# A change to a kernel

A Trainium2 kernel in raw Bass. Each change is traced through the code before it is run; then its result is given, and at the end why.

## The inputs

From the reference program:

~~~python
kernel_name = 'mk_seq_postln_d1_jaxref_r8_8e675a'
~~~

The reference program's inputs, by name, type and shape:

~~~text
L0_attn_x: float32 [4, 512, 256]
L0_attn_Wq: float32 [256, 256]
L0_attn_bq: float32 [256]
L0_attn_Wk: float32 [256, 256]
L0_attn_bk: float32 [256]
L0_attn_Wv: float32 [256, 256]
L0_attn_bv: float32 [256]
L0_attn_Wo: float32 [256, 256]
L0_attn_bo: float32 [256]
L0_ffn_w_gate: float32 [256, 8]
L0_ffn_w_gate_up: float32 [8, 256, 256]
L0_ffn_w_down: float32 [8, 128, 256]
L0_ffn_w_sh_gate_up: float32 [256, 1024]
L0_ffn_w_sh_down: float32 [512, 256]
~~~

## The kernel

This version passes the check below. Parts that the changes do not touch are left out, as marked.

~~~python
from contextlib import ExitStack
import numpy as np
import concourse.bass as bass
from concourse import mybir
F32 = mybir.dt.float32
F32R = mybir.dt.float32r
BF16 = mybir.dt.bfloat16
I32 = mybir.dt.int32
U32 = mybir.dt.uint32
ALU = mybir.AluOpType
ACT = mybir.ActivationFunctionType
AX = mybir.AxisListType
P = 128
NB, SEQ, D = 4, 512, 256
KD = D // P
NH, DH = 16, 16
HB = P // DH
NE, TOPK, IM, IS = 8, 2, 128, 512
CS = IS // P
TB = SEQ // P
T = NB * TB
TOK = NB * SEQ
NT = -(-((TOK * TOPK + NE * (P - 1)) // P) // 4) * 4
REG = TOK + P
SPARE = NE * REG
EPS_ATT, EPS_LN = 1e-6, 1e-5
AW = KD * 2 * D + KD * D + KD * D
WKV, WQ, WO = 0, KD * 2 * D, KD * 2 * D + KD * D
SH_GU = 0
SH_DN = SH_GU + KD * 2 * IS
EX = SH_DN + CS * D
EX_W = KD * 2 * IM + D
FW = EX + NE * EX_W
CHUNK = 512
NCH = FW // CHUNK
TAG = 2
HEAT = 12
DT = D + TAG
UNIT = 2
EARLY_B = 2
AHEAD = 2
RING = 4
WORDS = NT // RING + 1
WORD_TILES = RING + 2
NTW = (WORDS + 1) * RING
E_BITS = (NE - 1).bit_length()
C_ID, C_BLK = 0, P
C_HEAD = C_BLK + P
C_DEC = C_HEAD + HB
C_EPS = C_DEC + TB
C_IOTA = C_EPS + TB
C_TRI = C_IOTA + NE
C_TILE = C_TRI + P
C_TOK = C_TILE + NTW
C_FILL = C_TOK + T
NC_ = C_FILL + TAG
def build(nc, xT, x, watt, batt, bq, wffn, wgate, consts, out):
    x_scat = nc.dram_tensor("x_slots", [SPARE + P, DT], F32).ap()
    y_scat = nc.dram_tensor("y_pairs", [2 * TOK, D], F32).ap()
    ctx = ExitStack()
    with ctx:
        def sb(name, shape, dt=F32):
            return ctx.enter_context(nc.sbuf_tensor(name, shape, dt))
        def sem(name):
            return ctx.enter_context(nc.semaphore(name))
# ... lines 66 to 69 left out
        one_f = sb("one_f", [P, P], F32R)
        b_row = sb("b_row", [P, 3 * D], F32R)
        bq_sb = sb("bq_sb", [P, KD])
        wg_sb = sb("wg_sb", [P, KD, NE])
# ... lines 74 to 88 left out
        o_sb = sb("o_sb", [P, TB, DT])
        ot_hi = sb("ot_hi", [P, KD, SEQ], F32R)
        ot_lo = sb("ot_lo", [P, KD, SEQ], F32R)
        x1_t = sb("x1_t", [P, KD, SEQ])
        x1t_hi = sb("x1t_hi", [P, NB, KD, SEQ], F32R)
# ... lines 94 to 119 left out
        te_f = sb("te_f", [P, NTW])
        dst = sb("dst", [P, NT], U32)
        te_w = sb("te_w", [1, WORDS])
        te_i = sb("te_i", [1, WORDS], I32)
        b_raw = k_sb[:, 0:3, :].rearrange("p a d -> p (a d)")
        fill = sb("fill", [P, DT])
        sg, hf = xt_raw[:, 0], xt_raw[:, 1]
        hh_hi = xt_hi[:, :, :, :].rearrange("p a k n -> p (a k) n")
        hh_lo = xt_lo[:, :, :, :].rearrange("p a k n -> p (a k) n")
        def hh(b):
            if b % 2 == 0:
                return hh_hi, hh_lo
            return tuple(w[:, :].rearrange("p (c n) -> p c n", c=CS) for w in (wa_hi, wa_lo))
        xg = o_sb
        ey = x1_t[:, :, :].rearrange("p k (a n) -> p (k a) n", a=2)
        xe_hi, xe_lo = (o[:, 0, :].rearrange("p (a k n) -> p a k n", a=2, k=KD) for o in (ot_hi, ot_lo))
        he_hi, he_lo = (o[:, 1, 0:2 * IM].rearrange("p (a n) -> p a n", a=2) for o in (ot_hi, ot_lo))
        eg = q_t[:, 0, 0:2 * IM].rearrange("p (a n) -> p a n", a=2)
        eh = q_t[:, 1, 0:2 * IM].rearrange("p (a n) -> p a n", a=2)
        def homes(o):
            return o.rearrange("p (n i j d) -> p n i j d", n=1, i=UNIT, j=TOPK, d=D)
        free = [homes(k_sb[:, :, :].rearrange("p t d -> p (t d)")),
                homes(v_sb[:, :, :, :].rearrange("p t k n -> p (t k n)")[:, 0:TB * D]),
                homes(stage[:, :, :].rearrange("p a n -> p (a n)")),
                homes(x1_t[:, :, :].rearrange("p k n -> p (k n)")),
                homes(q_t[:, :, :].rearrange("p k n -> p (k n)")),
                homes(o_sb[:, :, :].rearrange("p t d -> p (t d)")[:, 0:TB * D])]
        n_pair = len(free)
        pair = [free[n % n_pair][:, 0] for n in range(T // UNIT)]
        ident = cst[:, C_ID:C_ID + P]
        blk = cst[:, C_BLK:C_BLK + P]
        headm = cst[:, C_HEAD:C_HEAD + HB]
        bank = [ctx.enter_context(nc.psum_tensor(f"bank{i}", [P, 512], F32)) for i in range(8)]
        lg_bank = bank[7][:, 0:TB * NE]
        def sum_bank(b, h):
            return bank[(4, 7)[h]] if b == NB - 1 else bank[5 + h]
        first_bank = [bank[n] for n in (0, 1, 4, 5)]
        def x1t_bank(b, m):
            return bank[(4, 6)[m]] if b == NB - 1 else bank[2 + m]
        names = """
            heat_ready b_cleared ones_ready bf_ready bias_in bias_ready cst_in small_in
            watt_in0 watt_in0b watt_in1 watt_in2 kvw_split qw_split ow_split
            xt_half_in xt_in0 xt_in1 xhi_half_out xlo_half_out xhi_ready xlo_first xlo_ready
            res_in0 res_in1 res_in2 res_in3 stage_in0 stage_in1 wf_split fill_made spare_in
            kv_mm kv_out q_mm q_out kvp_mm kvm_out num_mm o_out ot_mm ot_hi_out ot_lo_out
            y_mm r_out st_out mom_out nw_out nw_last_out x1_out
            x1t_mm x1f_out x1hi_out x1lo_out lg_mm lg_out
            hot_out gap_out exp_out wtop_out tags_out rank_mm base_out slots_out te_out rows_out pads_out pads_in
            scattered0 scattered1 scattered2 scattered3
            sgu_mm sg_out sh_out shh_out shl_out sdn_mm sres_out
            dst_out xt_e_mm xe_hi_out xe_lo_out egu_mm eg_out eh_out
            eht_mm he_hi_out he_lo_out ey_mm ey_out
            wy_out ysum_out add_out acc_out bn_out ln_out ln_last_out fin_out fin_last_out stored
            dve_chain pool_chain""".split()
        S = {n: sem(n) for n in names}
# ... lines 175 to 179 left out
        def rstd(g, link, h):
            va, y, m = nw[:, h, 0, :], nw[:, h, 1, :], nw[:, h, 3, :]
            link(g.tensor_scalar(va, mv[:, h, :, 1], EPS_LN, None, ALU.add),
                 g.tensor_scalar(m, mv[:, h, :, 0], -1.0, None, ALU.mult))
            link(g.tensor_tensor(y, va, power[:, h, :], ALU.pow))
            return g.tensor_tensor(m, m, y, ALU.mult)
        block = ctx.enter_context(nc.Block())
        @block.sync
        def _(sp):
            def load_xt(b):
                sp.dma_start(xt_raw[:, b % 2], xT[b].rearrange("p (k n) -> p k n", k=KD)).then_inc(xt_in[b % 2], 16)
            def load_res(b):
                sp.dma_start(x1[:, b * TB:(b + 1) * TB, 0:D], x[b].rearrange("(t p) d -> p t d", p=P)
                             ).then_inc(S[f"res_in{b}"], 16)
# ... lines 194 to 204 left out
            def load_chunk(i):
                if i >= 2:
                    sp.wait_ge(S["wf_split"], 2 * (i - 1))
                sp.dma_start(stage[:, i % 2, :], wffn[:, i * CHUNK:(i + 1) * CHUNK]).then_inc(stage_in[i % 2], 16)
# ... lines 209 to 228 left out
            for e in range(NE):
                pad = sp.value_load(pad_row[0:1, e:e + 1], min_val=0, max_val=SPARE - P)
                sp.dma_start(x_scat[bass.ds(pad, P), :], fill[:, :]).then_inc(S["pads_in"], 16)
            for b in range(NB):
                sp.wait_ge(S[f"scattered{b}"], 16 * TOPK * TB)
# ... lines 234 to 236 left out
            def load_tile(j, u):
                if j >= RING:
                    sp.wait_ge(S["xe_lo_out"], j - RING + 1)
                row = sp.value_load(row_i[0:1, RING - 1 + j:RING + j], min_val=0, max_val=SPARE)
                sp.dma_start(xg[:, u, :], x_scat[bass.ds(row, P), :]).then_inc(xg_in[u], 16)
            for j in range(NT):
                load_tile(j, j % RING)
            for u in range(RING):
                sp.wait_ge(ey_st[u], 16 * (NT // RING))
            for n in range(T // UNIT):
                if n >= n_pair:
# ... lines 248 to 262 left out
        def _(pe):
            mm = nc.tensor.matmul
            def split3(o, w_hi, w_lo, m_hi, m_lo, start, stop, **more):
                mm(o, w_hi, m_hi, start=start, stop=False, **more)
                mm(o, w_hi, m_lo, start=False, stop=False, **more)
                return mm(o, w_lo, m_hi, start=False, stop=stop, **more)
            def proj_kv(b, t):
# ... lines 270 to 277 left out
                for k in range(KD):
                    c = slice(t * P, (t + 1) * P)
                    w = slice(WKV + k * 2 * D, WKV + (k + 1) * 2 * D)
                    split3(o, xt_hi[:, b % 2, k, c], xt_lo[:, b % 2, k, c], wa_hi[:, w], wa_lo[:, w], k == 0, False)
                mm(o, one_f[:, :], b_row[:, 0:2 * D], start=False, stop=True).then_inc(S["kv_mm"], 1)
            def proj_q(b, ms=range(KD)):
                if b == 0:
# ... lines 285 to 296 left out
            def k_t_v(b):
                pe.wait_ge(S["kv_out"], TB * (b + 1))
                if b >= 1:
                    pe.wait_ge(S["ot_hi_out"], KD * (b - 1) + 1)
                    pe.wait_ge(S["ot_lo_out"], KD * (b - 1) + 1)
                for m in range(KD):
                    o = bank[4][:, m * (P + 1):(m + 1) * (P + 1)]
                    for t in range(TB):
                        last = mm(o, k_sb[:, t, m * P:(m + 1) * P], v_sb[:, t, m, :],
                                  start=(t == 0), stop=(t == TB - 1))
                last.then_inc(S["kvp_mm"], 1)
# ... lines 308 to 320 left out
            def o_transposed(b):
                if b >= 1:
                    pe.wait_ge(S["ot_lo_out"], KD * b)
                if b >= 2:
                    pe.wait_ge(S["lg_out"], b - 1)
                    pe.wait_ge(S["base_out"], b - 1)
                for t in range(TB):
                    pe.wait_ge(S["o_out"], TB * b + t + 1)
                    for m in range(KD):
                        last = nc.tensor.transpose(bank[(4, 7)[m]][:, t * P:(t + 1) * P],
                                                   o_sb[:, t, m * P:(m + 1) * P], ident)
                last.then_inc(S["ot_mm"], 1)
# ... lines 333 to 347 left out
            def x1_transposed(b):
                pe.wait_ge(S["x1_out"], TB * (b + 1))
                if b < NB - 2:
                    pe.wait_ge(S["q_out"], KD * (b + 3))
                for t in range(TB):
                    for m in range(KD):
                        last = nc.tensor.transpose(x1t_bank(b, m)[:, t * P:(t + 1) * P],
                                                   x1[:, b * TB + t, m * P:(m + 1) * P], ident)
                last.then_inc(S["x1t_mm"], 1)
            def router(b):
                pe.wait_ge(S["x1f_out"], KD * (b + 1))
                pe.wait_ge(S["ot_lo_out"], KD * min(b + 2, NB))
                if b >= 1:
                    pe.wait_ge(S["lg_out"], b)
                for t in range(TB):
                    for k in range(KD):
                        last = mm(lg_bank[:, t * NE:(t + 1) * NE], x1_t[:, k, t * P:(t + 1) * P], wg_sb[:, k, :],
                                  start=(k == 0), stop=(k == KD - 1))
                last.then_inc(S["lg_mm"], 1)
            def ranks(b):
                pe.wait_ge(S["hot_out"], b + 1)
                if b >= 2:
                    pe.wait_ge(S["r_out"], T)
                    pe.wait_ge(S["base_out"], b)
                o = bank[4 if b < 2 else 5][:, 0:(TB + 1) * NE]
                h = hot_m[:, b * TB * NE:(b + 1) * TB * NE]
                mm(o[:, 0:TB * NE], tri[:, :], h, start=True, stop=False, skip_group_check=True)
                for s in range(1, TB + 1):
                    last = mm(o[:, s * NE:], ones[:, :], h[:, 0:(TB + 1 - s) * NE], start=False, stop=(s == TB),
                              skip_group_check=True)
                last.then_inc(S["rank_mm"], 1)
            def shared_gu(b, c, part=None):
                i = b * CS + c
                if c == 0:
                    pe.wait_ge(S["x1hi_out"], KD * (b + 1))
                    pe.wait_ge(S["x1lo_out"], KD * (b + 1))
                if i >= 2:
                    pe.wait_ge(S["sh_out"], i - 1)
                for g in range(2) if part is None else (part,):
                    o = bank[2 * (i % 2) + g][:, :]
                    for k in range(KD):
                        w = slice(SH_GU + k * 2 * IS + g * IS + c * P, SH_GU + k * 2 * IS + g * IS + (c + 1) * P)
                        last = split3(o, wf_hi[:, w], wf_lo[:, w], x1t_hi[:, b, k, :], x1t_lo[:, b, k, :],
                                      k == 0, k == KD - 1)
                if part != 0:
                    last.then_inc(S["sgu_mm"], 1)
            def shared_dn(b, h):
                pe.wait_ge(S["shh_out"], CS * (b + 1))
                pe.wait_ge(S["shl_out"], CS * (b + 1))
                if b in (1, 2):
                    pe.wait_ge(S["sres_out"], 2 * (b - 1) + h + 1)
                m_hi, m_lo = hh(b)
                for t in (2 * h, 2 * h + 1):
# ... lines 401 to 407 left out
            def first_kv():
                def product(t, k):
                    mm(first_bank[t][:, :], xt_raw[:, 0, k, t * P:(t + 1) * P],
                       wa_raw[:, WKV + k * 2 * D:WKV + (k + 1) * 2 * D], start=(k == 0), stop=False)
                def bias(t):
                    mm(first_bank[t][:, :], one_f[:, :], b_row[:, 0:2 * D], start=False, stop=True
                       ).then_inc(S["kv_mm"], 1)
                pe.wait_ge(S["xt_half_in"], 16)
# ... lines 416 to 485 left out
            shared_gu(1, 2)
            ranks(NB - 1)
            shared_gu(1, 3)
            pe.wait_ge(S["base_out"], NB)
            shared_dn(0, 0)
            shared_dn(0, 1)
            shared_gu(2, 0)
            shared_dn(1, 0)
            shared_dn(1, 1)
            shared_gu(2, 1)
            def e_transposed(j, u, rounds):
                pe.wait_ge(xg_in[u], 16 * rounds)
                o = bank[(4, 7)[u % 2]]
                for k in range(KD):
                    last = nc.tensor.transpose(o[:, k * P:(k + 1) * P], xg[:, u, k * P:(k + 1) * P], ident)
                last.then_inc(S["xt_e_mm"], 1)
            def experts_of(q):
                word = pe.value_load(te_i[0:1, bass.ds(q, 1)], min_val=0, max_val=(1 << (E_BITS * WORD_TILES)) - 1)
                return [(word >> (E_BITS * n)) & (NE - 1) for n in range(WORD_TILES)]
            ex_hi, ex_lo = (o[:, EX:].rearrange("p (e n) -> p e n", e=NE) for o in (wf_hi, wf_lo))
            def e_gate_up(j, u, e):
                pe.wait_ge(S["xe_lo_out"], j + 1)
                o = bank[u % 2][:, 0:2 * IM]
                for k in range(KD):
                    n = slice(k * 2 * IM, (k + 1) * 2 * IM)
                    last = split3(o, xe_hi[:, u % 2, k, :], xe_lo[:, u % 2, k, :], ex_hi[:, bass.ds(e, 1), n],
                                  ex_lo[:, bass.ds(e, 1), n], k == 0, k == KD - 1)
                last.then_inc(S["egu_mm"], 1)
            def e_h_transposed(j, u):
                pe.wait_ge(S["eh_out"], j + 1)
                nc.tensor.transpose(bank[2 + u % 2][:, 0:P], eh[:, u % 2, :], ident).then_inc(S["eht_mm"], 1)
            def e_down(j, u, e):
                pe.wait_ge(S["he_lo_out"], j + 1)
                split3(bank[5 + u % 2][:, 0:D], he_hi[:, u % 2, :], he_lo[:, u % 2, :],
                       ex_hi[:, bass.ds(e, 1), KD * 2 * IM:], ex_lo[:, bass.ds(e, 1), KD * 2 * IM:],
                       True, True).then_inc(S["ey_mm"], 1)
            pe.wait_ge(S["te_out"], 1)
            pe.wait_ge(S["wf_split"], 2 * NCH)
            expert0, expert1, expert2 = experts_of(0)[RING - 1:]
            e_transposed(0, 0, 1)
            e_transposed(1, 1, 1)
            pe.wait_ge(S["sh_out"], EARLY_B * CS + AHEAD)
            e_gate_up(0, 0, expert0)
            e_transposed(2, 2, 1)
            e_gate_up(1, 1, expert1)
            e_h_transposed(0, 0)
            e_transposed(3, 3, 1)
            e_gate_up(2, 2, expert2)
            e_h_transposed(1, 1)
            pe.wait_ge(S["sres_out"], EARLY_B * 2)
            e_down(0, 0, expert0)
            for i in range(NT // RING - 1):
                experts = experts_of(i + 1)
                for v in range(RING):
                    s = i * RING + (v + 2)
                    e_transposed(s + 2, v, i + 2)
                    e_gate_up(s + 1, (v + 3) % RING, experts[v + 2])
                    e_h_transposed(s, (v + 2) % RING)
                    e_down(s - 1, (v + 1) % RING, experts[v])
            experts = experts_of(WORDS - 1)
            for s in range(NT - 2, NT + 1):
                if s + 1 < NT:
                    e_gate_up(s + 1, (s + 1) % RING, experts[s - NT + RING])
                if s < NT:
                    e_h_transposed(s, s % RING)
                e_down(s - 1, (s - 1) % RING, experts[s - NT + 2])
            pe.wait_ge(S["he_lo_out"], NT)
            for c in range(AHEAD, CS):
                shared_gu(2, c)
            for c in range(CS - 1):
                shared_gu(3, c)
            pe.wait_ge(S["ey_out"], NT)
            shared_dn(2, 0)
            shared_gu(3, CS - 1)
# ... lines 560 to 563 left out
        def _(act):
            copy, activation = nc.scalar.copy, nc.scalar.activation
            HS = SEQ // 2
            def load_half(h, into):
                act.dma_start(xt_raw[:, 0, :, h * HS:(h + 1) * HS],
                              xT[0].rearrange("p (k n) -> p k n", k=KD)[:, :, h * HS:(h + 1) * HS]).then_inc(into, 16)
# ... lines 570 to 575 left out
            def split_x_hi(b):
                act.wait_ge(xt_in[b % 2], 16 * (b // 2 + 1))
                if b >= 2:
                    act.wait_ge(S["q_mm"], KD * (b - 1))
                for k in range(KD):
                    last = copy(xt_hi[:, b % 2, k, :], xt_raw[:, b % 2, k, :])
                last.then_inc(S["xhi_ready"], 1)
            def kv_out(b, t):
                act.wait_ge(S["kv_mm"], b * TB + t + 1)
                if b >= 1 and t == 0:
                    act.wait_ge(S["kvp_mm"], b)
                o = first_bank[t] if b == 0 else bank[t % 2]
                activation(k_sb[:, t, :], o[:, 0:D], ACT.Relu, scale=cst[:, C_DEC + t:C_DEC + t + 1])
                copy(v_sb[:, t, :, 0:P], o[:, D:2 * D].rearrange("p (k n) -> p k n", k=KD)).then_inc(S["kv_out"], 1)
            def q_out(b, ms=range(KD)):
                for m in ms:
                    act.wait_ge(S["q_mm"], KD * b + m + 1)
                    if b >= 1:
                        act.wait_ge(S["num_mm"], TB * b)
                    activation(q_t[:, m, :], bank[2 + m][:, :], ACT.Relu, bias=bq_sb[:, m:m + 1]).then_inc(S["q_out"], 1)
            def ot_hi_out(b):
                act.wait_ge(S["ot_mm"], b + 1)
                if b >= 1:
                    act.wait_ge(S["y_mm"], TB * b)
                for m in range(KD):
                    copy(ot_hi[:, m, :], bank[(4, 7)[m]][:, :]).then_inc(S["ot_hi_out"], 1)
            def x1_apply(b):
                if b == NB - 1:
                    act.wait_ge(S["nw_last_out"], 1)
                else:
                    act.wait_ge(S["nw_out"], b + 1)
                for t in range(TB):
                    r = x1[:, b * TB + t, 0:D]
                    activation(r, r, ACT.Identity, scale=nw[:, b, 1, t:t + 1], bias=nw[:, b, 3, t:t + 1]
                               ).then_inc(S["x1_out"], 1)
            def x1f_out(b):
                act.wait_ge(S["x1t_mm"], b + 1)
                if b >= 1:
                    act.wait_ge(S["lg_mm"], b)
                    act.wait_ge(S["x1lo_out"], KD * b)
                for m in range(KD):
                    copy(x1_t[:, m, :], x1t_bank(b, m)[:, :]).then_inc(S["x1f_out"], 1)
                act.wait_ge(S["x1f_out"], KD * (b + 1))
                for m in range(KD):
                    copy(x1t_hi[:, b, m, :], x1_t[:, m, :]).then_inc(S["x1hi_out"], 1)
            def shared_sg(b, c):
                i = b * CS + c
                act.wait_ge(S["sgu_mm"], i + 1)
                if i >= 2:
                    act.wait_ge(S["sh_out"], i - 1)
                activation(sg[:, i % 2, :], bank[2 * (i % 2)][:, :], ACT.Silu).then_inc(S["sg_out"], 1)
            def shared_hh(b, c):
                i = b * CS + c
                act.wait_ge(S["sh_out"], i + 1)
                if c == 0 and b == 1:
                    act.wait_ge(S["y_mm"], T)
                if c == 0 and b >= 2:
                    act.wait_ge(S["sdn_mm"], 2 * (b - 1))
                copy(hh(b)[0][:, c, :], hf[:, i % 2, :]).then_inc(S["shh_out"], 1)
            for h, (loaded, done) in enumerate(((S["xt_half_in"], S["xhi_half_out"]), (xt_in[0], S["xhi_ready"]))):
                n = slice(h * SEQ // 2, (h + 1) * SEQ // 2)
                act.wait_ge(loaded, 16)
                copy(xt_hi[:, 0, :, n], xt_raw[:, 0, :, n]).then_inc(done, 1)
            act.wait_ge(S["cst_in"], 16)
            kv_out(0, 0)
# ... lines 641 to 678 left out
            shared_hh(1, 0)
            for c in range(1, CS):
                shared_sg(1, c)
                shared_hh(1, c)
            act.wait_ge(S["gap_out"], 1)
            activation(wtmp[:, 1, :], wtmp[:, 0, :], ACT.Exp).then_inc(S["exp_out"], 1)
            activation(warm[:, 1:2], warm[:, 0:1], ACT.Silu)
            for c in range(AHEAD):
                shared_sg(2, c)
                shared_hh(2, c)
            def e_x_hi(j, u):
                act.wait_ge(S["xt_e_mm"], j + 1)
                copy(xe_hi[:, u % 2, :, :], bank[(4, 7)[u % 2]][:, 0:KD * P].rearrange("p (k n) -> p k n", k=KD)
                     ).then_inc(S["xe_hi_out"], 1)
            def e_silu(j, u):
                act.wait_ge(S["egu_mm"], j + 1)
                activation(eg[:, u % 2, :], bank[u % 2][:, 0:IM], ACT.Silu).then_inc(S["eg_out"], 1)
            def e_h_hi(j, u):
                act.wait_ge(S["eht_mm"], j + 1)
                copy(he_hi[:, u % 2, :], bank[2 + u % 2][:, 0:P]).then_inc(S["he_hi_out"], 1)
            def e_y(j, u, rounds):
                act.wait_ge(S["ey_mm"], j + 1)
                if rounds is not None:
                    act.wait_ge(ey_st[u], 16 * rounds)
                copy(ey[:, u, :], bank[5 + u % 2][:, 0:D]).then_inc(S["ey_out"], 1)
            act.wait_ge(S["y_mm"], T)
            act.wait_ge(S["lg_mm"], NB)
            act.wait_ge(S["num_mm"], T)
            e_x_hi(0, 0)
            e_x_hi(1, 1)
            e_silu(0, 0)
            e_x_hi(2, 2)
            e_silu(1, 1)
            e_h_hi(0, 0)
            e_x_hi(3, 3)
            e_silu(2, 2)
            e_h_hi(1, 1)
            act.wait_ge(S["x1lo_out"], KD * NB)
            e_y(0, 0, None)
            for s in range(2, 2 + RING - 1):
                e_x_hi(s + 2, (s + 2) % RING)
                e_silu(s + 1, (s + 1) % RING)
                e_h_hi(s, s % RING)
                e_y(s - 1, s - 1, None)
            with act.Fori(0, NT // RING - 2) as i:
                for v in range(RING):
                    s = i * RING + (v + RING + 1)
                    e_x_hi(s + 2, (v + 3) % RING)
                    e_silu(s + 1, (v + 2) % RING)
                    e_h_hi(s, (v + 1) % RING)
                    e_y(s - 1, v, i + 1)
            for s in range(NT - 3, NT + 1):
                if s + 2 < NT:
                    e_x_hi(s + 2, (s + 2) % RING)
                if s + 1 < NT:
                    e_silu(s + 1, (s + 1) % RING)
                if s < NT:
                    e_h_hi(s, s % RING)
                e_y(s - 1, (s - 1) % RING, (s - 1) // RING)
            def apply_norm(b, t):
                act.wait_ge(S["ln_out"], b + 1)
                r = x1[:, b * TB + t, 0:D]
                activation(r, r, ACT.Identity, scale=nw[:, b, 1, t:t + 1], bias=nw[:, b, 3, t:t + 1]
                           ).then_inc(S["fin_out"], 1)
            def weigh(n):
                act.wait_ge(pair_in[n], 16)
                act.wait_ge(S["wtop_out"], 1)
                for i in range(n * UNIT, (n + 1) * UNIT):
                    for j in range(TOPK):
                        y = pair[n][:, i % UNIT, j, :]
                        activation(y, y, ACT.Identity, scale=w_top[:, j, i:i + 1]).then_inc(S["wy_out"], 1)
# ... lines 750 to 769 left out
        def _(dve):
            v = nc.vector
            chain = [0]
            def link(*instructions):
                for ins in instructions:
                    chain[0] += 1
                    ins.then_inc(S["dve_chain"], 1)
                dve.wait_ge(S["dve_chain"], chain[0])
            def split_w(at, n):
                raw = wa_raw[:, at:at + n]
                link(v.tensor_copy(wa_hi[:, at:at + n], raw))
                return v.tensor_tensor(wa_lo[:, at:at + n], raw, wa_hi[:, at:at + n].bitcast(F32), ALU.subtract)
            v.memset(heat[:, :], 0.0).then_inc(S["heat_ready"], 1)
            v.memset(warm[:, :], 0.0).then_inc(S["b_cleared"], 1)
# ... lines 784 to 789 left out
            def split_first_x_lo(h, made, done):
                dve.wait_ge(made, 1)
                n = slice(h * SEQ // 2, (h + 1) * SEQ // 2)
                v.tensor_tensor(xt_lo[:, 0, :, n], xt_raw[:, 0, :, n], xt_hi[:, 0, :, n].bitcast(F32), ALU.subtract
                                ).then_inc(done, 1)
            split_first_x_lo(0, S["xhi_half_out"], S["xlo_half_out"])
            dve.wait_ge(S["bias_in"], 32)
            link(v.tensor_copy(b_row[:, :], b_raw[:, :]))
            v.tensor_tensor(b_row[32:33, :], b_raw[32:33, :], b_row[32:33, :].bitcast(F32), ALU.subtract
                            ).then_inc(S["bias_ready"], 1)
            dve.wait_ge(S["watt_in1"], 16)
# ... lines 801 to 814 left out
            def kvm_out(b):
                dve.wait_ge(S["kvp_mm"], b + 1)
                if b >= 1:
                    dve.wait_ge(S["num_mm"], TB * b)
                o = bank[4][:, 0:KD * (P + 1)].rearrange("p (m n) -> p m n", m=KD)
                v.tensor_tensor(kvm[:, :, 0:P], o[:, :, 0:P], blk.unsqueeze(1).broadcast_to([P, KD, P]), ALU.mult)
                v.tensor_tensor(kvm[:, :, P:P + HB], o[:, :, P:P + 1].broadcast_to([P, KD, HB]),
                                headm.unsqueeze(1).broadcast_to([P, KD, HB]), ALU.mult).then_inc(S["kvm_out"], 1)
            def o_out(b, t):
                dve.wait_ge(S["num_mm"], TB * b + t + 1)
                o = bank[5 + t % 2][:, 0:KD * (P + HB)].rearrange("p (k n) -> p k n", k=KD)
                zt = z[:, t % 2]
                link(v.tensor_scalar(zt, o[:, :, P:P + HB], cst[:, C_EPS + t:C_EPS + t + 1], None, ALU.add))
                link(v.reciprocal(zt, zt))
                if t == 0 and b >= 1:
                    dve.wait_ge(S["ot_mm"], b)
                v.tensor_tensor(o_sb[:, t, 0:D].rearrange("p (k h e) -> p k h e", k=KD, h=HB),
                                o[:, :, 0:P].rearrange("p k (h e) -> p k h e", h=HB),
                                zt.unsqueeze(3).broadcast_to([P, KD, HB, DH]), ALU.mult).then_inc(S["o_out"], 1)
            def ot_lo_out(b):
                if b >= 1:
                    dve.wait_ge(S["y_mm"], TB * b)
                for m in range(KD):
                    dve.wait_ge(S["ot_hi_out"], KD * b + m + 1)
                    v.tensor_tensor(ot_lo[:, m, :], bank[(4, 7)[m]][:, :], ot_hi[:, m, :].bitcast(F32),
                                    ALU.subtract).then_inc(S["ot_lo_out"], 1)
            def moments(b):
                dve.wait_ge(S[f"res_in{b}"], 16)
                def stats(t):
                    dve.wait_ge(S["r_out"], TB * b + t + 1)
                    v.bn_stats(stat[:, t, :], x1[:, b * TB + t, 0:D]).then_inc(S["st_out"], 1)
# ... lines 846 to 875 left out
            def shared_h(b, c):
                i = b * CS + c
                dve.wait_ge(S["sg_out"], i + 1)
                if i >= 2:
                    dve.wait_ge(S["shh_out"], i - 1)
                    dve.wait_ge(S["shl_out"], i - 1)
                v.tensor_tensor(hf[:, i % 2, :], bank[2 * (i % 2) + 1][:, :], sg[:, i % 2, :], ALU.mult
                                ).then_inc(S["sh_out"], 1)
            def shared_lo(b, c):
                i = b * CS + c
                dve.wait_ge(S["shh_out"], i + 1)
                m_hi, m_lo = hh(b)
                v.tensor_tensor(m_lo[:, c, :], hf[:, i % 2, :], m_hi[:, c, :].bitcast(F32), ALU.subtract
                                ).then_inc(S["shl_out"], 1)
            def shared_out(b, h):
                dve.wait_ge(S["sdn_mm"], 2 * b + h + 1)
                r = x1[:, b * TB + 2 * h:b * TB + 2 * h + 2, 0:D]
                if h == 0:
                    dve.wait_ge(S[f"scattered{b}"], 16 * TOPK * TB)
                if b >= EARLY_B:
                    dve.wait_ge(S["acc_out"], (b - EARLY_B) * TB + 2 * h + 2)
                v.tensor_tensor(r, sum_bank(b, h)[:, :].rearrange("p (i d) -> p i d", i=2), r, ALU.add
                                ).then_inc(S["sres_out"], 1)
            def gap():
                v.tensor_tensor(wtmp[:, 0, :], top_v[:, :, 1], top_v[:, :, 0], ALU.subtract).then_inc(S["gap_out"], 1)
            def slots(b):
                dve.wait_ge(S["rank_mm"], b + 1)
# ... lines 903 to 914 left out
            def tile_experts():
                c, ct = cnt, cnt_i
                v.tensor_copy(pad_row[:, :], base[:, NB, :]).then_inc(S["pads_out"], 1)
                link(v.tensor_tensor(c[:, 5, :], base[:, NB, :], base[:, 0, :], ALU.subtract))
                link(v.tensor_scalar(ct[:, 0, :], c[:, 5, :], float(P - 1), None, ALU.add))
                link(v.tensor_scalar(ct[:, 1, :], ct[:, 0, :], P.bit_length() - 1, None, ALU.logical_shift_right))
# ... lines 921 to 928 left out
                link(v.tensor_reduce(row_f[:, 0, :], te_n[:, :, :], AX.X, ALU.add))
                link(v.tensor_tensor(row_f[:, 0, :], nth, row_f[:, 0, :], ALU.subtract),
                     v.tensor_scalar(row_f[:, 1, :], te_f[:, :], float(REG), None, ALU.mult))
                link(v.scalar_tensor_tensor(row_f[:, 0, :], row_f[:, 0, :], float(P), row_f[:, 1, :], ALU.mult, ALU.add),
                     v.tensor_scalar(te_f[:, :], te_f[:, :], float(NE - 1), None, ALU.min))
                v.tensor_scalar(row_i[:, :], row_f[:, 0, :], float(SPARE), None, ALU.min).then_inc(S["rows_out"], 1)
                def column(n):
                    return te_f[0:1, :].rearrange("p (q w) -> p q w", w=RING)[:, n // RING:n // RING + WORDS, n % RING]
                link(v.tensor_copy(te_w[:, :], column(WORD_TILES - 1)))
                for n in reversed(range(WORD_TILES - 1)):
# ... lines 939 to 943 left out
            def weights():
                dve.wait_ge(S["exp_out"], 1)
                link(v.tensor_scalar(wtmp[:, 2, :], wtmp[:, 1, :], 1.0, None, ALU.add))
                link(v.reciprocal(w_top[:, 0, :], wtmp[:, 2, :]))
                v.tensor_tensor(w_top[:, 1, :], wtmp[:, 1, :], w_top[:, 0, :], ALU.mult).then_inc(S["wtop_out"], 1)
                dve.wait_ge(S["wtop_out"], 1)
# ... lines 950 to 994 left out
            shared_out(0, 1)
            weights()
            shared_h(2, 0)
            shared_lo(2, 0)
            shared_out(1, 0)
            shared_out(1, 1)
            shared_h(2, 1)
            shared_lo(2, 1)
            def e_x_lo(j, u):
                dve.wait_ge(S["xe_hi_out"], j + 1)
                v.scalar_tensor_tensor(dst[:, bass.ds(j, 1)], xg[:, u, D + 1:DT], te_f[:, bass.ds(j + (RING - 1), 1)],
                                       xg[:, u, D:D + 1], ALU.not_equal, ALU.add).then_inc(S["dst_out"], 1)
                v.tensor_tensor(xe_lo[:, u % 2, :, :],
                                bank[(4, 7)[u % 2]][:, 0:KD * P].rearrange("p (k n) -> p k n", k=KD),
                                xe_hi[:, u % 2, :, :].bitcast(F32), ALU.subtract).then_inc(S["xe_lo_out"], 1)
            def e_h(j, u):
                dve.wait_ge(S["eg_out"], j + 1)
                v.tensor_tensor(eh[:, u % 2, :], bank[u % 2][:, IM:2 * IM], eg[:, u % 2, :], ALU.mult
                                ).then_inc(S["eh_out"], 1)
            def e_h_lo(j, u):
                dve.wait_ge(S["he_hi_out"], j + 1)
                v.tensor_tensor(he_lo[:, u % 2, :], bank[2 + u % 2][:, 0:P], he_hi[:, u % 2, :].bitcast(F32),
                                ALU.subtract).then_inc(S["he_lo_out"], 1)
            e_x_lo(0, 0)
            e_x_lo(1, 1)
            e_h(0, 0)
            e_x_lo(2, 2)
            e_h(1, 1)
            e_h_lo(0, 0)
            e_x_lo(3, 3)
            e_h(2, 2)
            e_h_lo(1, 1)
            with dve.Fori(0, NT // RING - 1) as i:
                for w in range(RING):
                    s = i * RING + (w + 2)
                    e_x_lo(s + 2, w)
                    e_h(s + 1, (w + 3) % RING)
                    e_h_lo(s, (w + 2) % RING)
            e_h(NT - 1, (NT - 1) % RING)
            for s in (NT - 2, NT - 1):
                e_h_lo(s, s % RING)
            def combine(n):
                dve.wait_ge(pair_in[n], 16)
                for j in reversed(range(TOPK)):
                    for i in range(n * UNIT, (n + 1) * UNIT):
                        r = x1[:, i, 0:D]
                        ins = v.scalar_tensor_tensor(r, pair[n][:, i % UNIT, j, :], w_top[:, j, i:i + 1], r,
                                                     ALU.mult, ALU.add)
                        if j == 0:
                            ins.then_inc(S["acc_out"], 1)
                    if j:
                        link(ins)
            def last_moments(b, ts):
                for t in ts:
                    if b < EARLY_B:
                        dve.wait_ge(S["add_out"], (b * TB + t) // UNIT + 1)
                    else:
                        dve.wait_ge(S["sres_out"], 2 * b + t // 2 + 1)
                    last = v.bn_stats(stat_end[:, b, t, :], x1[:, b * TB + t, 0:D])
                link(last)
                for t in ts:
                    v.bn_aggr(mv[:, b, t, :], stat_end[:, b, t, :]).then_inc(S["bn_out"], 1)
            def apply_norm(b, t):
                dve.wait_ge(S["ln_last_out"], t // 2 + 1)
                r = x1[:, b * TB + t, 0:D]
                v.tensor_scalar(r, r, mv[:, b, t, 0:1], nw[:, b, 1, t:t + 1], ALU.subtract, ALU.mult
                                ).then_inc(S["fin_last_out"], 1)
            def h_and_lo(b, c):
                shared_h(b, c)
                shared_lo(b, c)
# ... lines 1065 to 1085 left out
        def _(pool):
# ... lines 1087 to 1094 left out
            def link(*instructions):
                for ins in instructions:
                    chain[0] += 1
                    ins.then_inc(S["pool_chain"], 1)
                pool.wait_ge(S["pool_chain"], chain[0])
            def x1_norm(b):
                pool.wait_ge(S["mom_out"], TB * (b + 1))
                rstd(g, link, slice(b, b + 1)).then_inc(S["nw_last_out" if b == NB - 1 else "nw_out"], 1)
            def split_x_lo(b):
                pool.wait_ge(S["xhi_ready"], b + 1)
                for k in range(KD):
                    last = g.tensor_tensor(xt_lo[:, b % 2, k, :], xt_raw[:, b % 2, k, :],
                                           xt_hi[:, b % 2, k, :].bitcast(F32), ALU.subtract)
                last.then_inc(S["xlo_ready"], 1)
            def split_chunk(i):
                pool.wait_ge(stage_in[i % 2], 16 * (i // 2 + 1))
                c = slice(i * CHUNK, (i + 1) * CHUNK)
                g.tensor_copy(wf_hi[:, c], stage[:, i % 2, :]).then_inc(S["wf_split"], 1)
                pool.wait_ge(S["wf_split"], 2 * i + 1)
                g.tensor_tensor(wf_lo[:, c], stage[:, i % 2, :], wf_hi[:, c].bitcast(F32), ALU.subtract
                                ).then_inc(S["wf_split"], 1)
            def x1_lo(b):
                pool.wait_ge(S["x1hi_out"], KD * (b + 1))
                for m in range(KD):
                    g.tensor_tensor(x1t_lo[:, b, m, :], x1_t[:, m, :], x1t_hi[:, b, m, :].bitcast(F32),
                                    ALU.subtract).then_inc(S["x1lo_out"], 1)
            def scatter(b, part):
                if part == 0:
                    pool.wait_ge(S["slots_out"], b + 1)
                    pool.wait_ge(S["tags_out"], 2 * (b + 1))
                    pool.wait_ge(S["x1_out"], TB * (b + 1))
                half = TB // 2
                first = b * TB + part * half
                for t in range(first, first + half):
                    for j in range(TOPK):
                        pool.indirect_dma_start(out=x_scat,
                                                out_offset=bass.IndirectOffsetOnAxis(ap=slot[:, j, t:t + 1], axis=0),
                                                in_=x1[:, t, :], in_offset=None).then_inc(S[f"scattered{b}"], 16)
            def landed(b, part):
                pool.wait_ge(S[f"scattered{b}"], 16 * TOPK * (TB // 2) * (part + 1))
# ... lines 1135 to 1167 left out
            def send(j, u):
                pool.wait_ge(S["ey_out"], j + 1)
                pool.wait_ge(S["dst_out"], j + 1)
                pool.indirect_dma_start(out=y_scat, out_offset=bass.IndirectOffsetOnAxis(ap=dst[:, j:j + 1], axis=0),
                                        in_=ey[:, u, :], in_offset=None,
                                        bounds_check=2 * TOK - 1, oob_is_err=False).then_inc(ey_st[u], 16)
            for j in range(NT):
                send(j, j % RING)
            def sum_choices(n):
                pool.wait_ge(S["wy_out"], TOPK * UNIT * (n + 1))
                g.tensor_tensor(pair[n][:, :, 0, :], pair[n][:, :, 0, :], pair[n][:, :, 1, :], ALU.add
                                ).then_inc(S["ysum_out"], 1)
            def add_sum(n):
                pool.wait_ge(S["ysum_out"], n + 1)
                pool.wait_ge(S["sres_out"], n + 1)
                r = x1[:, n * UNIT:(n + 1) * UNIT, 0:D]
                g.tensor_tensor(r, pair[n][:, :, 0, :], r, ALU.add).then_inc(S["add_out"], 1)
# ... lines 1185 to 1217 left out
def rows(w):
    return w.reshape(-1, P, w.shape[-1]).transpose(1, 0, 2).reshape(P, -1)
def kernel(**inputs):
# ... lines 1221 to 1239 left out
    aps = [nc.dram_tensor(f"in_{n}", v.shape, mybir.dt.from_np(v.dtype), kind="ExternalInput").ap()
           for n, v in arrays.items()]
    out = nc.dram_tensor("out_0", [NB, SEQ, D], F32, kind="ExternalOutput").ap()
# ... lines 1243 to 1246 left out
~~~

## The check

Each version is built for the chip and then run in the instruction-level simulator with its race detector on. The run must end, and the outputs must be finite and agree with the reference within bounds. A version can fail by a data race, a semaphore race, a deadlock, NaN or inf, wrong values, a read of memory that it has not written, or a refusal by the build. The simulator fills memory that was never written with NaN and refuses most reads of bytes that still belong to an earlier tile. The race detector takes semaphore waits and drains, with what follows from them, as order. Queue order serves between TensorE's matmuls and transposes, except in the row-tile case below; on another engine it does not order a compute instruction's write after an earlier compute instruction's read, whatever the distance. It also counts as data races, when nothing orders them, two engines on one PSUM bank and 32-partition quadrant, reads included; two matmuls from different row tiles of one tiling mode into one bank and quadrant; and two Pool instructions in which different Q7 cores both read or both write the same 16 partitions, the cores being counted from each operand's start partition. A wait on an engine's compute instruction covers its earlier compute instructions. Most reads of SBUF or PSUM bytes last written under another tensor's name are refused, padding included.

## Change 1, to the kernel above

~~~diff
--- before.py
+++ after.py
@@ -132,8 +132,11 @@
             return tuple(w[:, :].rearrange("p (c n) -> p c n", c=CS) for w in (wa_hi, wa_lo))
         xg = o_sb
         ey = x1_t[:, :, :].rearrange("p k (a n) -> p (k a) n", a=2)
-        xe_hi, xe_lo = (o[:, 0, :].rearrange("p (a k n) -> p a k n", a=2, k=KD) for o in (ot_hi, ot_lo))
-        he_hi, he_lo = (o[:, 1, 0:2 * IM].rearrange("p (a n) -> p a n", a=2) for o in (ot_hi, ot_lo))
+        xe_hi, xe_lo = (o[:, :, :].rearrange("p k (a n) -> p (k a) n", a=TB // 2).rearrange(
+            "p a (k n) -> p a k n", k=KD) for o in (ot_hi, ot_lo))
+        he_hi, he_lo = (b_row[:, n * 2 * IM:(n + 1) * 2 * IM].rearrange("p (a n) -> p a n", a=2) for n in range(2))
+        def xe_bank(u):
+            return bank[(4, 7)[u % 2]][:, (u // 2) * KD * P:(u // 2 + 1) * KD * P]
         eg = q_t[:, 0, 0:2 * IM].rearrange("p (a n) -> p a n", a=2)
         eh = q_t[:, 1, 0:2 * IM].rearrange("p (a n) -> p a n", a=2)
         def homes(o):
@@ -495,7 +498,7 @@
             shared_gu(2, 1)
             def e_transposed(j, u, rounds):
                 pe.wait_ge(xg_in[u], 16 * rounds)
-                o = bank[(4, 7)[u % 2]]
+                o = xe_bank(u)
                 for k in range(KD):
                     last = nc.tensor.transpose(o[:, k * P:(k + 1) * P], xg[:, u, k * P:(k + 1) * P], ident)
                 last.then_inc(S["xt_e_mm"], 1)
@@ -508,7 +511,7 @@
                 o = bank[u % 2][:, 0:2 * IM]
                 for k in range(KD):
                     n = slice(k * 2 * IM, (k + 1) * 2 * IM)
-                    last = split3(o, xe_hi[:, u % 2, k, :], xe_lo[:, u % 2, k, :], ex_hi[:, bass.ds(e, 1), n],
+                    last = split3(o, xe_hi[:, u, k, :], xe_lo[:, u, k, :], ex_hi[:, bass.ds(e, 1), n],
                                   ex_lo[:, bass.ds(e, 1), n], k == 0, k == KD - 1)
                 last.then_inc(S["egu_mm"], 1)
             def e_h_transposed(j, u):
@@ -524,12 +527,13 @@
             expert0, expert1, expert2 = experts_of(0)[RING - 1:]
             e_transposed(0, 0, 1)
             e_transposed(1, 1, 1)
+            e_transposed(2, 2, 1)
             pe.wait_ge(S["sh_out"], EARLY_B * CS + AHEAD)
             e_gate_up(0, 0, expert0)
-            e_transposed(2, 2, 1)
+            e_transposed(3, 3, 1)
             e_gate_up(1, 1, expert1)
             e_h_transposed(0, 0)
-            e_transposed(3, 3, 1)
+            e_transposed(4, 0, 2)
             e_gate_up(2, 2, expert2)
             e_h_transposed(1, 1)
             pe.wait_ge(S["sres_out"], EARLY_B * 2)
@@ -538,7 +542,8 @@
                 experts = experts_of(i + 1)
                 for v in range(RING):
                     s = i * RING + (v + 2)
-                    e_transposed(s + 2, v, i + 2)
+                    if s + 3 < NT:
+                        e_transposed(s + 3, (v + 1) % RING, i + 2 + (v + 1) // RING)
                     e_gate_up(s + 1, (v + 3) % RING, experts[v + 2])
                     e_h_transposed(s, (v + 2) % RING)
                     e_down(s - 1, (v + 1) % RING, experts[v])
@@ -688,7 +693,7 @@
                 shared_hh(2, c)
             def e_x_hi(j, u):
                 act.wait_ge(S["xt_e_mm"], j + 1)
-                copy(xe_hi[:, u % 2, :, :], bank[(4, 7)[u % 2]][:, 0:KD * P].rearrange("p (k n) -> p k n", k=KD)
+                copy(xe_hi[:, u, :, :], xe_bank(u).rearrange("p (k n) -> p k n", k=KD)
                      ).then_inc(S["xe_hi_out"], 1)
             def e_silu(j, u):
                 act.wait_ge(S["egu_mm"], j + 1)
@@ -706,30 +711,29 @@
             act.wait_ge(S["num_mm"], T)
             e_x_hi(0, 0)
             e_x_hi(1, 1)
+            e_x_hi(2, 2)
             e_silu(0, 0)
-            e_x_hi(2, 2)
+            e_x_hi(3, 3)
             e_silu(1, 1)
             e_h_hi(0, 0)
-            e_x_hi(3, 3)
+            e_x_hi(4, 0)
             e_silu(2, 2)
             e_h_hi(1, 1)
             act.wait_ge(S["x1lo_out"], KD * NB)
             e_y(0, 0, None)
             for s in range(2, 2 + RING - 1):
-                e_x_hi(s + 2, (s + 2) % RING)
+                e_x_hi(s + 3, (s + 3) % RING)
                 e_silu(s + 1, (s + 1) % RING)
                 e_h_hi(s, s % RING)
                 e_y(s - 1, s - 1, None)
             with act.Fori(0, NT // RING - 2) as i:
                 for v in range(RING):
                     s = i * RING + (v + RING + 1)
-                    e_x_hi(s + 2, (v + 3) % RING)
+                    e_x_hi(s + 3, v)
                     e_silu(s + 1, (v + 2) % RING)
                     e_h_hi(s, (v + 1) % RING)
                     e_y(s - 1, v, i + 1)
             for s in range(NT - 3, NT + 1):
-                if s + 2 < NT:
-                    e_x_hi(s + 2, (s + 2) % RING)
                 if s + 1 < NT:
                     e_silu(s + 1, (s + 1) % RING)
                 if s < NT:
@@ -1004,9 +1008,8 @@
                 dve.wait_ge(S["xe_hi_out"], j + 1)
                 v.scalar_tensor_tensor(dst[:, bass.ds(j, 1)], xg[:, u, D + 1:DT], te_f[:, bass.ds(j + (RING - 1), 1)],
                                        xg[:, u, D:D + 1], ALU.not_equal, ALU.add).then_inc(S["dst_out"], 1)
-                v.tensor_tensor(xe_lo[:, u % 2, :, :],
-                                bank[(4, 7)[u % 2]][:, 0:KD * P].rearrange("p (k n) -> p k n", k=KD),
-                                xe_hi[:, u % 2, :, :].bitcast(F32), ALU.subtract).then_inc(S["xe_lo_out"], 1)
+                v.tensor_tensor(xe_lo[:, u, :, :], xe_bank(u).rearrange("p (k n) -> p k n", k=KD),
+                                xe_hi[:, u, :, :].bitcast(F32), ALU.subtract).then_inc(S["xe_lo_out"], 1)
             def e_h(j, u):
                 dve.wait_ge(S["eg_out"], j + 1)
                 v.tensor_tensor(eh[:, u % 2, :], bank[u % 2][:, IM:2 * IM], eg[:, u % 2, :], ALU.mult
@@ -1017,21 +1020,25 @@
                                 ALU.subtract).then_inc(S["he_lo_out"], 1)
             e_x_lo(0, 0)
             e_x_lo(1, 1)
+            e_x_lo(2, 2)
             e_h(0, 0)
-            e_x_lo(2, 2)
+            e_x_lo(3, 3)
             e_h(1, 1)
             e_h_lo(0, 0)
-            e_x_lo(3, 3)
+            e_x_lo(4, 0)
             e_h(2, 2)
             e_h_lo(1, 1)
-            with dve.Fori(0, NT // RING - 1) as i:
+            with dve.Fori(0, NT // RING - 2) as i:
                 for w in range(RING):
                     s = i * RING + (w + 2)
-                    e_x_lo(s + 2, w)
+                    e_x_lo(s + 3, (w + 1) % RING)
                     e_h(s + 1, (w + 3) % RING)
                     e_h_lo(s, (w + 2) % RING)
-            e_h(NT - 1, (NT - 1) % RING)
-            for s in (NT - 2, NT - 1):
+            for s in range(NT - RING - 2, NT):
+                if s + 3 < NT:
+                    e_x_lo(s + 3, (s + 3) % RING)
+                if s + 1 < NT:
+                    e_h(s + 1, (s + 1) % RING)
                 e_h_lo(s, s % RING)
             def combine(n):
                 dve.wait_ge(pair_in[n], 16)
~~~

### Trace

1. The hunks in order.
- Views: `xe_hi`, `xe_lo` become four slots of [KD, 128] over all of `ot_hi`/`ot_lo`. `he_hi`, `he_lo` move to `b_row` columns 0:256 and 256:512. `xe_bank(u)` is `bank[(4, 7)[u % 2]]`, columns `(u // 2) * 256` onward.
- PE `e_transposed` writes `xe_bank(u)`.
- PE `e_gate_up` reads slot `u` instead of `u % 2`.
- PE prologue: tile 2 is transposed before the `sh_out` wait, tiles 3 and 4 move one place earlier.
- PE loop: it transposes tile `s + 3` into slot `(v + 1) % RING`, with new rounds on `xg_in`.
- ACT `e_x_hi` reads `xe_bank(u)` and writes slot `u`.
- ACT order runs one tile ahead, and the tail loses `e_x_hi`.
- DVE `e_x_lo` reads `xe_bank(u)` and writes slot `u`.
- DVE order runs one tile ahead, the `Fori` is one trip shorter, and the tail is longer.

2. Shapes. TOK = 2048, so (4096 + 1016) // 128 = 39, rounded up to NT = 40. `ot_hi` is [128, 2, 512]. With `a=TB // 2` = 2 it becomes [128, 4, 256], then [128, 4, 2, 128], so u = 0..3 is in range. `b_row` has 3·D = 768 columns, and 512 are used. It is F32R like `ot_hi`, so the operand dtypes are unchanged. The bank map is:
- u=0: bank 4, columns 0:256
- u=1: bank 7, columns 0:256
- u=2: bank 4, columns 256:512
- u=3: bank 7, columns 256:512

All four fit the 512 columns. No SBUF is added.

3. Can the writes into `b_row` overtake its earlier readers? The printed readers are the PE bias matmuls `mm(o, one_f[:, :], b_row[:, 0:2 * D], ...)`. ACT's `e_h_hi(0, 0)` waits on `eht_mm` ≥ 1, a later PE instruction, and a wait on an engine's compute instruction covers its earlier compute instructions. DVE's `e_h_lo` waits on `he_hi_out`, which follows from that. DVE's own early read of `b_row[32:33, :]` precedes `eh_out`, which `e_h_transposed` waits for. `he_hi` and `he_lo` are written under the name `b_row` before `e_down` reads them, ordered by `he_lo_out`. Parts of `proj_kv`, `proj_o` and `proj_q` are left out. The printed accesses are ordered.

4. Does every tile get exactly one transpose, one hi and one lo?
- PE: the prologue does tiles 0–4. The loop has i = 0..8 and s = 2..37. At s=2 it does tile 5 in slot 1 with rounds 2, and tile 5 is the second load of slot 1. At s=5 (v=3) it does tile 8 in slot 0 with rounds 0+2+1 = 3, the third load. At s=20 (i=4, v=2) it does tile 23 in slot 3 with rounds 6 = 23//4+1. At s=36 it does tile 39 in slot 3 with rounds 10. s=37 is skipped by `if s + 3 < NT`.
- ACT: tiles 0–4, then s=2..4 gives 5–7. The `Fori` has i = 0..7 and s = 5..36, giving tiles 8–39 in slot v, and (4i+v+8) % 4 = v.
- DVE: tiles 0–4, then the `Fori` s = 2..33 gives 5–36. The tail `range(34, 40)` gives 37–39, `e_h` 35–39 and `e_h_lo` 34–39.

Each counter reaches 40, and slots agree on all three engines.

5. Is there a cycle of waits? `load_tile(4, 0)` needs `xe_lo_out` ≥ 1, which comes from `e_x_lo(0, 0)`, and that needs nothing that PE issues after the first transpose. In general the transpose of tile j needs `xe_lo_out` ≥ j−3. On DVE, `e_x_lo(j−4)` sits behind `e_h` and `e_h_lo` of older tiles, whose PE producers were issued earlier. ACT's `e_x_hi(3, 3)` sits behind `e_silu(0, 0)`, which needs `egu_mm` ≥ 1, and PE issues `e_gate_up(0, 0)` before tile 3's transpose. No printed wait looks forward, so no deadlock arises.

6. Does the transpose of tile 2 meet the readers of tile 0 in bank 4? In the old order the PE lines were `e_transposed(0, 0, 1)`, `e_transposed(1, 1, 1)`, the `sh_out` wait, `e_gate_up(0, 0, expert0)`, `e_transposed(2, 2, 1)`. `e_gate_up` begins with `pe.wait_ge(S["xe_lo_out"], j + 1)`, so DVE's read of bank 4 for tile 0 was finished before tile 2 was written. ACT's read was finished too, through `xe_hi_out`.

In the new order `e_transposed(2, 2, 1)` directly follows tile 1. Its only wait is `pe.wait_ge(xg_in[u], 16 * rounds)`, which is `xg_in[2]` ≥ 16. That load is `load_tile(2, 2)`, and with j = 2 < RING it skips the `xe_lo_out` wait. The SP waits printed before it are on `wf_split` and `scattered`. The SP lines just before `load_tile` are left out, but they also precede the load of tile 0, so they cannot wait on tile 0's evacuation.

Meanwhile ACT runs `act.wait_ge(S["xt_e_mm"], j + 1)` with value 1 and then `copy(xe_hi[:, 0, ...], xe_bank(0)...)`, reading bank 4 columns 0:256 on all 128 partitions. PE writes bank 4 columns 256:512 on all 128 partitions. ACT's other waits (`y_mm`, `lg_mm`, `num_mm`) name earlier PE work, so ACT is not ordered after tile 2's transpose. PE has waited on neither `xe_hi_out` nor `xe_lo_out`, so the transpose is not ordered after ACT.

The Trainium skill, PSUM — Partial Sum Buffer, states that two engines on one bank and quadrant collide even at disjoint columns, and that guarding must go by bank and quadrant rather than by address. The check counts the same pair as a data race. The split into column halves separates addresses only. This is a PSUM bank conflict between the transpose of tile 2 and `e_x_hi(0, 0)`. DVE's `e_x_lo(0, 0)`, which waits only on `xe_hi_out` ≥ 1, is equally unordered with that transpose.

7. Does it recur? Before `e_transposed(3, 3, 1)` into bank 7, PE has waited for `xe_lo_out` ≥ 1 only, while tile 1's readers of bank 7 are covered at ≥ 2. ACT's `e_x_hi(1, 1)` could be covered indirectly, but `sh_out` ≥ 10 comes from `shared_h(2, 1)`, which precedes all of this, so it is not. In the loop at s=20, the transpose of tile 23 follows `e_gate_up(20)` with `xe_lo_out` ≥ 21. It also follows `e_h_transposed(19)` with `eh_out` ≥ 20. On DVE, `e_h(19)` comes after `e_x_lo(21)` in the s=18 step, so that wait covers tile 21, the previous user of bank 7, and steady state is ordered. The gap is confined to the prologue: tiles 2 and 3, and tile 4 against tile 2, where PE holds `xe_lo_out` ≥ 2 and `eh_out` ≥ 1. `e_h(0, 0)` follows `e_x_lo(2, 2)`, so tile 4 is covered.

8. SBUF slot reuse. `e_x_hi(4, 0)` overwrites slot 0, which `e_gate_up(0, 0)` read. It waits on `xt_e_mm` ≥ 5, a later PE instruction, which covers that read. DVE's read of `xe_hi` slot 0 is covered through the load's `xe_lo_out` wait. Slots 2 and 3 now occupy `ot_hi[:, 1, :]`, and `act.wait_ge(S["y_mm"], T)` precedes their first write.

9. Weighing. Shapes, counts, liveness and SBUF reuse close, and the build has no new operand form to refuse. The first fault is the unordered pair on bank 4 from step 6: PE's transpose of tile 2 against ACT's and DVE's reads of tile 0. No semaphore joins them on any schedule. The same pair on bank 7 for tiles 3 and 1 comes next. The forecast is that the detector reports a data race, a PSUM bank conflict, at the start of the expert phase.

Verdict before the run: it fails with a data race (chance of passing: 3 in 100).

### Result

The version failed with a data race.

~~~text
PsumBankConflict: PSUM bank conflict (core 0): Activation READ(bank4) and the earlier PE WRITE(bank4) both use PSUM bank 4, partitions 0-31, and nothing orders them: the earlier instruction is PE instruction #670 and engine Activation is only synchronized with PE instructions through #666.
Prior Instruction I-1719 :  PE Matmult out=[dt.float32@bank4_set+384:[[512, 128], [1, 128]]] in=[dt.float32@cst_set:[[474, 128], [1, 128]], dt.float32@o_sb_set+644:[[1032, 128], [1, 128]]] start_tensor_calc=True stop_tensor_calc=True is_transpose=True tile_size=(128, 128) tile_position=(0, 0)  update:S[xt_e_mm]++1
Current Instruction I-4153 : ACT TensorCopy wait:S[xt_e_mm]>=1 out=[dt.float32r@ot_hi_set:[[1024, 128], [1, 256]]] in=[dt.float32@bank4_set:[[512, 128], [1, 256]]]  update:S[xe_hi_out]++1
~~~

## Trying a fix

Step 6 found it: `o_sb` offset 644 = 2·258 + 128 and `bank4` offset 384 mark tile 2's second transpose, PE #670; ACT's tile-0 copy is synchronized only through #666. `e_transposed` must wait for tile `j - 2`'s last reader, which also mends step 7's tile 3.

~~~diff
--- before.py
+++ after.py
@@ -499,4 +499,6 @@
             def e_transposed(j, u, rounds):
                 pe.wait_ge(xg_in[u], 16 * rounds)
+                if j >= 2:
+                    pe.wait_ge(S["xe_lo_out"], j - 1)
                 o = xe_bank(u)
                 for k in range(KD):
~~~

`xe_lo_out` at `j - 1` puts both readers of tile `j - 2` before the next write of its bank, and hence before ACT's read of tile `j`. The new risk is a deadlock: `e_x_lo(0, 0)` and `e_x_lo(1, 1)` need only transposes already issued, and in the loop `e_x_lo(s + 1)` needs only older PE work. Banks 0 to 3 stay ordered through `eh_out` and `he_lo_out`. A fault resting on left-out lines remains possible. Chance of passing: 90 in 100.

The patched version passed the check.

The run confirms that `xe_lo_out` at `j - 1` cures the fault; no chip ran the patched version. It gives up an overlap: `e_x_lo(0, 0)` follows `shared_h(2, 1)` on DVE, so tile 2 in effect still waits for the `sh_out` count. From tile 4 on the wait repeats order that step 7 found. "need only transposes already issued" is too narrow: both also follow `shared_h(2, 1)`, whose PE work was issued earlier.

## Why change 1 failed

The deciding rule is in the check and in the Trainium skill, PSUM — Partial Sum Buffer: two engines on one bank and quadrant need an order, even at disjoint columns. In the original kernel `e_gate_up(0, 0, expert0)` stood before tile 2's transpose and supplied it by waiting for `xe_lo_out` ≥ 1. A chip would be harmed whenever the accesses overlap: the skill reports a collision error and mostly wrong read data (not run).

The trace in hindsight. Step 6 decided it. Step 7 lists tile 4 against tile 2 in the gap, but its next sentence rightly clears it. Step 6 leaned on left-out SP lines and on ACT's `y_mm`, `lg_mm` and `num_mm` waits naming earlier PE work; the message settles that nothing ordered the pair. Step 3 rested partly on left-out readers of `b_row`; the patched version keeps that view and passes the check. The DVE pair on bank 4 and step 7's pair on bank 7 follow from the code but were not reported; the patch orders both, and no run tested either alone.

To carry over. When a change deepens a ring of PSUM slots by placing two slots in halves of one bank, check for each write, prologue first, that waits, or what follows from them, order it against every other engine's accesses to that whole bank and quadrant, not only to those columns.
